# A change to a kernel

A Trainium2 kernel in raw Bass. Each change is traced through the code before it is run; then its result is given, and at the end why.

## The inputs

The reference program's inputs, by name, type and shape:

~~~text
x: float32 [4, 512, 1024]
ctx_4096: float32 [4, 64, 1024]
mask_BxS2_ik0: int32 [4, 64]
L0_xattn_lora_B: float32 [8, 1024, 64]
L0_xattn_router_W: float32 [8, 1024]
L0_xattn_router_b: float32 [8]
L1_xattn_Wq: float32 [1024, 1024]
L1_xattn_bq: float32 [1024]
L1_xattn_Wk: float32 [1024, 1024]
L1_xattn_bk: float32 [1024]
L1_xattn_Wv: float32 [1024, 1024]
L1_xattn_bv: float32 [1024]
L1_xattn_Wo: float32 [1024, 1024]
L1_xattn_bo: float32 [1024]
L1_xattn_ln_g: float32 [1024]
L1_xattn_ln_b: float32 [1024]
~~~

## The kernel

This version passes the check below. Parts that the changes do not touch are left out, as marked.

~~~python
from contextlib import ExitStack
import concourse.bass as bass
from concourse import mybir
F32 = mybir.dt.float32
F32R = mybir.dt.float32r
I32 = mybir.dt.int32
U8 = mybir.dt.uint8
ALU = mybir.AluOpType
ACT = mybir.ActivationFunctionType
AX_X = mybir.AxisListType.X
P = 128
NB = 4
TOK = 512
TT = TOK // P
H = 1024
HALF = H // 2
KC = H // P
NH = 32
HD = H // NH
HPC = P // HD
V = 64
# ... lines 22 to 28 stand in the diff
LORA_SCALE = 32.0 / R
FAR = 3.0e38
# ... lines 31 to 33 left out
CTX_PARTS = (slice(0, 1), slice(1, 2), slice(2, 4), slice(4, 8))
U = 256
TU = U // P
UNITS = NB * TOK // U
CHUNKS = UNITS * KC
TILES = NB * TOK // P
GROUPS = 2 * TILES
# ... lines 41 to 47 stand in the diff
AT_B = AT_ACT + 32768
AT_X = AT_B + 32768
AT_U = AT_X + 16384
AT_U_SB = AT_U + 16384
AT_SIGN = AT_U_SB + 4096
AT_FINITE = AT_SIGN + 8192
AT_H_T = AT_FINITE + 1024
AT_HN = AT_H_T + 6144
# ... lines 56 to 62 stand in the diff
       + [("V", k) for k in range(KC)] + [("Q", k) for k in Q_FIRST])
PLACE = {what: n for n, what in enumerate(SEQ)}
# ... lines 65 to 67 left out
def slot_of(what, k):
    return k if what == "Q" or (what == "V" and k < 2) else 5 + k % 3
def leave(i, g, part):
    return [("exit_high", i, g, part), ("exit_low", i, g, part)]
# ... lines 72 to 77 stand in the diff
    out += [("half", 0, 0), ("context_in", 0), ("half", 0, 1), ("keys", 0)]
    for n in range(1, HALVED):
# ... lines 80 to 99 stand in the diff
        for n, k in enumerate(Q_FIRST if i == 0 else range(KC)):
            out += [("query", i, 0, k)] + beside[i].get(n, [])
            if i == NB - 1 and n == 1:
                return out
        out += leave(i, 0, 0) + leave(i, 0, 1)
# ... lines 105 to 116 stand in the diff
        out += [("query", i, 1, KC - 1)] + leave(i, 1, 0) + [held]
        if late:
# ... lines 119 to 122 left out
def second_phase():
    last = NB - 1
    left = {s: [("query", last, 0, s + 2)] for s in range(6)}
    left[0] += [("flush", last, KC - 1)]
    left[4] += [("exit_high", last, 0, 0)]
    left[5] += [("exit_low", last, 0, 0)] + leave(last, 0, 1)
# ... lines 129 to 135 left out
def run(stages):
    for what, *index in first_phase() + [("zero",)] + second_phase():
        if what in stages:
            stages[what](*index)
# ... lines 140 to 144 left out
def wait(eng, sem, value):
    if value > 0:
        eng.wait_ge(sem, value)
# ... lines 148 to 150 left out
def xattn_kernel(nc, xT, ctxT, mask, BT, rW, rb, WqT, WkT, WvT, biases, WoT, ln_g, ln_b, out):
    x_v = xT.rearrange("b (k p) t -> b k p t", p=P)
# ... lines 153 to 157 left out
    k_d = nc.dram_tensor("keys", (2, NB, P, KC, V), F32, kind="Internal").ap()
    v_d = nc.dram_tensor("values", (2, NB * V, H), F32, kind="Internal").ap()
# ... lines 160 to 162 left out
    v_heads = v_d.rearrange("l (b v) (c g s d) -> l b g s v c d", v=V, g=2, s=2, d=HD)
    out_v = out.rearrange("b (t p) n -> (b t) p n", p=P)
    with ExitStack() as ctx:
        def sb(name, shape, dt=F32):
            return ctx.enter_context(nc.sbuf_tensor(name, shape, dt))
        def at(name, shape, offset, dt=F32):
            return nc.alloc_sbuf_tensor_at(name, shape, dt, offset=offset)
        def sem(name):
            return ctx.enter_context(nc.semaphore(name))
        ident = sb("ident", [P, P])
        bias_c = sb("bias_c", [P, 4, KC])
        bq_c, bk_c, bv_c, bo_c = (bias_c[:, k, :] for k in range(4))
        rw_c = sb("rw_c", [P, KC, NR])
        eps_c = sb("eps_c", [P, 1])
        mask_f = sb("mask_f", [P, NB, V])
# ... lines 178 to 189 stand in the diff
        stats = sb("stats", [P, 2, 6])
        last_stats = sb("last_stats", [P, 4, 6])
        mv = sb("mv", [P, 2])
        log_var = sb("log_var", [P, 1])
        guess = sb("guess", [P, 1])
        nudge = sb("nudge", [P, 1])
        rstd = sb("rstd", [P, 1])
        offset = sb("offset", [P, 1])
        assert nc.sbuf_base <= BASE
        w_hi = at("w_hi", [P, KC, H], AT_W_HI, F32R)
        w_lo = at("w_lo", [P, KC, H], AT_W_LO, F32R)
        act_hi = at("act_hi", [P, KC, TOK], AT_ACT, F32R)
        act_lo = at("act_lo", [P, KC, TOK], AT_ACT + 16384, F32R)
        b_hi = at("b_hi", [P, RC, H], AT_B, F32R)
        b_lo = at("b_lo", [P, RC, H], AT_B + 16384, F32R)
# ... lines 205 to 226 stand in the diff
        vbd = at("vbd", [P, KC, 2, P], AT_B + 16384, F32R)
        cx_raw = [at(f"cx_raw{k}", [P, 2, U], AT_B + 24576 + 2048 * k) for k in range(2)]
# ... lines 229 to 232 left out
        s_sb = [at(f"s_sb{k}", [P, TU * HPC, V], AT_U + 2048 * k) for k in range(4)]
        p_hi = [at(f"p_hi{k}", [P, 2, U], AT_U + 8192 + 2048 * k, F32R) for k in range(2)]
        p_lo = [at(f"p_lo{k}", [P, 2, U], AT_U + 12288 + 2048 * k, F32R) for k in range(2)]
        qb = [at(f"qb{k}", [P, 2, U], AT_U_SB + 2048 * k, F32R) for k in range(4)]
        wo_at = [(AT_STAGE, AT_STAGE + 4096), (AT_SIGN + 4096, AT_FINITE)] + [
# ... lines 238 to 242 left out
        lb_b = at("lb_b", [P, H], AT_QS + 4096)
        ps = ctx.enter_context(nc.psum_tensor("ps", [P, 8, 512], F32))
# ... lines 245 to 258 stand in the diff
        half_in = [[sem(f"half_in{n}{half}") for half in range(2)] for n in range(HALVED)]
        half_hi, half_lo = sem("half_hi"), sem("half_lo")
        stage_hi, stage_lo = sem("stage_hi"), sem("stage_lo")
        ctxhi_done, ctxlo_done, a_step, mask_step = sem("ctxhi_done"), sem("ctxlo_done"), sem("a_step"), sem("mask_step")
        k_mm, k_bank, k_copied, v_mm = sem("k_mm"), sem("k_bank"), sem("k_copied"), sem("v_mm")
# ... lines 264 to 271 stand in the diff
        h_shifted, hn_copied = sem("h_shifted"), sem("hn_copied")
        hn_stored = [sem(f"hn_stored{k}") for k in range(2)]
# ... lines 274 to 293 left out
        gain_done, out_ready = sem("gain_done"), sem("out_ready")
        last_gain, last_out = sem("last_gain"), sem("last_out")
# ... lines 296 to 301 stand in the diff
        def tile_at(s, c_tile, shift):
            return 2 * (s // KC - shift) + c_tile
        block = ctx.enter_context(nc.Block())
        @block.sync
        def _(sp):
# ... lines 307 to 313 left out
                    load_weight(BEHIND[n])
            def load_half(n, half):
# ... lines 316 to 322 stand in the diff
            load_context(0)
            load_half(0, 1)
# ... lines 325 to 331 left out
            sp.dma_start(rw_c[:], rW).then_inc(rw_in, 16)
            for c in range(KC):
                load_x(0, c)
            load_weight(5)
# ... lines 336 to 341 stand in the diff
                    load_behind(n)
            def split(n):
                load_behind(n)
            def key_parts(b):
                sp.wait_ge(klo_done, b + 1)
                for l, part in enumerate((k_hi[b][:], k_lo[:, b, :, :])):
                    sp.dma_start(k_d[l, b], part.bitcast(F32)).then_inc(k_stored, 16)
            def values_out():
# ... lines 350 to 355 left out
            def rows(i, c):
# ... lines 357 to 366 left out
            def flush(i, c):
# ... lines 368 to 381 left out
            def output_weight_in():
# ... lines 383 to 399 left out
            def load_keys(b, half, cs):
                for l in range(2):
                    for j in range(HPC if b or l == 0 else 0):
                        rows = slice(HD * j, HD * j + HD)
                        sp.dma_start(kbd[l][rows, j, cs, :].bitcast(F32), k_d[l, b, rows, cs, :]).then_inc(k_in[half], 16)
            def load_values(b, half):
                cs = slice(4 * half, 4 * half + 4)
# ... lines 407 to 412 left out
            def load_q(n):
                u, c = n // KC, n % KC
                a = KC * (u // 2) + c
                wait(sp, s_mm, n - 3)
                sp.wait_ge(q_stored[a % 4], 16 * (a // 4 + 1))
                sp.dma_start(qb[n % 4][:].bitcast(F32), q_d[u // 2, c, :, :, U * (u % 2):U * (u % 2) + U]).then_inc(q_in[n % 4], 16)
            def zero():
# ... lines 420 to 426 stand in the diff
                load_keys(0, 0, slice(0, KC))
# ... lines 428 to 430 left out
            def load_res(n):
                wait(sp, out_stored[n % 4], 16 * (n // 4))
                sp.dma_start(z_sb[n % 4][:], h_tiles[n]).then_inc(res_in[n % 4], 16)
            def store_out(n):
# ... lines 435 to 437 left out
                else:
                    for half in range(2):
                        cols = slice(half * HALF, (half + 1) * HALF)
                        sp.wait_ge(last_out, half + 1)
                        sp.dma_start(out_v[n, :, cols], z_sb[n % 4][:, cols]).then_inc(out_stored[n % 4], 16)
            def step(s):
# ... lines 444 to 489 left out
        def _(pe):
            def three(dst, pairs, first=True, last=True):
                n = len(pairs)
                for j, (lh, ll, rh, rl) in enumerate(pairs):
                    pe.matmul(dst, lh, rh, start=(first and j == 0), stop=False)
                    pe.matmul(dst, lh, rl, start=False, stop=False)
                    mm = pe.matmul(dst, ll, rh, start=False, stop=(last and j == n - 1))
                return mm
# ... lines 498 to 500 left out
            def keys(k):
# ... lines 502 to 508 left out
                for side in range(2):
# ... lines 510 to 517 left out
                    elif side == 0:
                        pe.wait_ge(stage_lo, PLACE["K", k] + 1)
                    for c in chunks:
# ... lines 521 to 524 left out
                        mm = pe.matmul(ps_k[c], weight(w_lo, c), ctx_hi[:, k, :], start=False, stop=closes)
                        if closes:
                            mm.then_inc(k_bank, 1)
                if k < KC - 1:
                    mm.then_inc(k_mm, 1)
            def values(k):
                slot = slot_of("V", k)
                pe.wait_ge(stage_lo, PLACE["V", k] + 1)
                for g in range(4):
                    t, cols = g // 2, slice(g % 2 * HALF, (g % 2 + 1) * HALF)
                    if k == 0:
                        pe.wait_ge(k_copied, 2 * g + 2)
                    rows = slice(t * P, (t + 1) * P)
# ... lines 538 to 573 stand in the diff
                    first, last = k == Q_FIRST[0], k == Q_FIRST[-1]
                else:
                    first, last = k == 0, k == KC - 1
                if g == 0:
                    pe.wait_ge(hlo_done, KC * i + k + 1)
                for _, j in exits(i, g, 0) + exits(i, g, 1) if last else enumerate(range(4)):
                    if first:
# ... lines 581 to 584 left out
                    cols = slice((4 * g + j) * P, (4 * g + j + 1) * P)
                    mm = three(ps_q[j], [(w_hi[:, k, cols], w_lo[:, k, cols], act_hi[:, k, :], act_lo[:, k, :])],
                               first=first, last=last)
                    if last:
                        mm.then_inc(q_mm, 1)
                if not last:
                    mm.then_inc(block_mm, 1)
            def pair(n, k):
                for j in range(2):
# ... lines 594 to 596 left out
                    cols = slice(c * P, (c + 1) * P)
                    mm = three(ps_q[2 + j], [(w_hi[:, k, cols], w_lo[:, k, cols], act_hi[:, k, :], act_lo[:, k, :])],
                               first=(k == 0), last=(k == KC - 1))
# ... lines 600 to 603 left out
            def scores(n):
# ... lines 605 to 613 left out
                for t in range(TU):
                    rows = slice(t * P, (t + 1) * P)
                    mm = three(ps_s[c % 2][:, t * HPC * V:(t + 1) * HPC * V].rearrange("p (h v) -> p h v", v=V),
                               [(qb[n % 4][:, 0, rows], qb[n % 4][:, 1, rows], kbd[0][:, :, c, :], kbd[1][:, :, c, :])])
                mm.then_inc(s_mm, 1)
            def p_transposed(n):
# ... lines 620 to 622 left out
                for g in range(2):
                    for t in range(TU):
                        mm = pe.transpose(ps_t[c % 2][:, g, t * P:(t + 1) * P],
# ... lines 626 to 628 left out
            def context(n):
# ... lines 630 to 635 left out
                for g in range(2):
                    pe.matmul(ps_v[c % 2][:, g, :], vbd[:, c, g, :], p_hi[c % 2][:, g, :], start=True, stop=False)
                    mm = pe.matmul(ps_v[c % 2][:, g, :], vbd[:, c, g, :], p_lo[c % 2][:, g, :], start=False, stop=True)
                mm.then_inc(pv_mm, 1)
            def projection(o, part):
# ... lines 641 to 645 left out
                rows, cols = slice(t * P, (t + 1) * P), slice(half * HALF, (half + 1) * HALF)
                for k in range(4 * part, 4 * part + 4):
# ... lines 648 to 651 left out
                    mm = three(ps_o[half], [(cx_hi[u][:, k, rows], cx_lo[u][:, k, rows], wo_hi[k][:, cols], wo_lo[k][:, cols])],
                               first=(k == 0), last=(k == KC - 1))
                if part == 1:
                    mm.then_inc(o_mm, 1)
            def last_projection(quarter):
                u, rows, cols = (UNITS - 1) % 2, slice((TU - 1) * P, TU * P), slice(HALF + quarter * U, HALF + quarter * U + U)
# ... lines 658 to 661 left out
                three((ps_o[1], ps_s[0])[quarter][:, 0:U], [(cx_hi[u][:, k, rows], cx_lo[u][:, k, rows], wo_hi[k][:, cols], wo_lo[k][:, cols])
                                                            for k in range(KC)]).then_inc(o_mm, 1)
            def step(s):
# ... lines 665 to 671 left out
                elif live(o, GROUPS):
# ... lines 673 to 679 stand in the diff
            dve.memset(act_hi[:, 0, :].bitcast(F32), 0.0).then_inc(warm_set, 1)
            def context_in(part):
                ks = CTX_PARTS[part]
                dve.wait_ge(ctxhi_done, part + 1)
                dve.tensor_tensor(ctx_lo[:, ks, :], ctx_t[:, ks, :], ctx_hi[:, ks, :], ALU.subtract).then_inc(ctxlo_done, 1)
            def adapter():
# ... lines 686 to 695 stand in the diff
                dve.wait_ge((half_hi, stage_hi)[side], n + 1)
                dve.tensor_tensor(w_lo[:, s, cols], stage[n][:, cols], w_hi[:, s, cols], ALU.subtract).then_inc((half_lo, stage_lo)[side], 1)
            def split(n):
                dve.wait_ge(stage_hi, n + 1)
                dve.tensor_tensor(split_part({"B": b_lo, "W": w_lo}, n), stage[LANDS[n]][:],
                                  split_part({"B": b_hi, "W": w_hi}, n), ALU.subtract).then_inc(stage_lo, 1)
            def key_parts(b):
                dve.wait_ge(khi_done, b + 1)
                dve.tensor_tensor(k_lo[:, b, :, :], k_full[:, b, :, :], k_hi[b][:], ALU.subtract).then_inc(klo_done, 1)
            def values_out():
                for g in range(4):
                    dve.wait_ge(vhi_done, g + 1)
                    dve.tensor_tensor(kv_sb[g][:, 1, :], ps_q[g], kv_sb[g][:, 0, :], ALU.subtract).then_inc(vlo_done, 1)
            def mask_addend():
                flat = mask_f[:].rearrange("p b v -> p (b v)")
                dve.wait_ge(mask_in, 16)
                dve.tensor_scalar(flat, mask_i[:], 0.0, None, ALU.not_equal).then_inc(mask_step, 1)
                dve.wait_ge(mask_step, 1)
                dve.tensor_reduce(n_set[:], mask_f[:], AX_X, ALU.add).then_inc(mask_step, 1)
                dve.wait_ge(mask_step, 2)
                dve.reciprocal(n_inv[:], n_set[:]).then_inc(mask_step, 1)
                dve.tensor_scalar(flat, mask_i[:], 0.0, FAR, ALU.is_equal, ALU.mult).then_inc(mask_step, 1)
                dve.wait_ge(mask_step, 4)
# ... lines 719 to 749 stand in the diff
            def rows(i, c):
# ... lines 751 to 753 left out
                wait(dve, hn_stored[j % 2], 16 * P // B * (j // 2))
                dve.transpose(hn_sb[j % 2][:, :, m % 2, :], h_t[m % 3][:].rearrange("p (t n) -> p t n", n=B)).then_inc(hn_copied, 1)
            def update(i, c):
                m = KC * i + c
                t_c = x_sb[:, c, :]
                if c:
                    h_low(m - 1)
                dve.wait_ge(up_mm, m + 1)
                dve.scalar_tensor_tensor(t_c, ps_up[c % 2], LORA_SCALE, t_c, ALU.mult, ALU.add).then_inc(t_ready, 1)
                wait(dve, edge_ready, m - 1)
                wait(dve, h_ready, m - 1)
                dve.wait_ge(t_ready, m + 1)
                dve.tensor_scalar(finite[m % 2][:], t_c, 0.0, 0.0, ALU.mult, ALU.is_equal).then_inc(f_ready, 1)
                dve.tensor_scalar(bound[m % 2][:], t_c, EDGE, -EDGE, ALU.min, ALU.max).then_inc(bound_ready, 1)
            def select(i, c):
                m = KC * i + c
                dve.wait_ge(bound_ready, m + 1)
                wait(dve, hn_copied, m - 2)
# ... lines 772 to 776 left out
            def last_low(i):
                h_low(KC * i + KC - 1)
            def flush(i, c):
# ... lines 780 to 854 left out
            def step(s):
# ... lines 856 to 869 left out
                for at_c, n in ((2, tile_at(s, 0, 2)), (6, tile_at(s, 1, 2))):
# ... lines 871 to 877 stand in the diff
            dve.wait_ge(gain_in, 32)
            dve.wait_ge(ag_done, TILES)
            for cols in halves:
                dve.scalar_tensor_tensor(z_sb[3][:, cols], z_sb[3][:, cols], mv[:, 0:1], g_b[:, cols],
                                         ALU.subtract, ALU.mult).then_inc(last_gain, 1)
            dve.wait_ge(last_gain, 2)
            dve.wait_ge(rstd_done, TILES)
            for cols in halves:
                dve.scalar_tensor_tensor(z_sb[3][:, cols], z_sb[3][:, cols], rstd[:, 0:1], lb_b[:, cols],
                                         ALU.mult, ALU.add).then_inc(last_out, 1)
        @block.scalar
        def _(act):
            act.preload_act_table_set("natural_log_exp_and_others")
            def context_in(part):
                ks = CTX_PARTS[part]
                act.wait_ge(ctx_in[part], 16)
                act.activation(ctx_hi[:, ks, :], ctx_t[:, ks, :], ACT.Copy).then_inc(ctxhi_done, 1)
            def half(n, side):
                cols = slice(side * HALF, (side + 1) * HALF)
                act.wait_ge(half_in[n][side], 16)
                wait(act, k_mm, n - 2)
                act.activation(w_hi[:, slot_of("K", n), cols], stage[n][:, cols], ACT.Copy).then_inc((half_hi, stage_hi)[side], 1)
            def split(n):
                what, k = SEQ[n]
                act.wait_ge(stage_in[LANDS[n]], 16 * LANDED[n])
                if what == "K":
                    wait(act, k_mm, k - 2)
                if what == "V" and k in (2, 3):
                    act.wait_ge(k_mm, k + 4)
                if what == "V" and k == 4:
                    act.wait_ge(k_bank, 4)
                if what == "V" and k >= 5:
                    act.wait_ge(v_mm, k - 2)
                if what == "Q" and k < 2:
                    act.wait_ge(v_mm, k + 1)
                if what == "Q" and k in (2, 3):
                    for j in (2 * k - 4, 2 * k - 3):
                        act.wait_ge(v_stored[j], 32)
                if what == "Q" and k >= 4:
                    act.wait_ge(v_mm, KC)
                act.activation(split_part({"B": b_hi, "W": w_hi}, n), stage[LANDS[n]][:], ACT.Copy).then_inc(stage_hi, 1)
            def keys_out():
                act.wait_ge(small_in, 16)
                act.wait_ge(stage_lo, PLACE["B", RC - 1] + 1)
                for c in range(KC):
                    act.wait_ge(k_bank, c // 2 + 1)
                    act.activation(k_full[:, :, c, :], ps_k[c].rearrange("p (b v) -> p b v", v=V), ACT.Identity,
                                   bias=bk_c[:, c:c + 1]).then_inc(k_copied, 1)
# ... lines 926 to 947 stand in the diff
            def flush(i, c):
                if c == KC - 2:
                    add_bias(KC * i + KC - 1)
            def select(i, c):
# ... lines 952 to 954 left out
                if m == KC - 2:
                    values_out()
# ... lines 957 to 961 left out
                act.activation(act_hi[:, c, :], h_t[m % 3][:], ACT.Copy).then_inc(hhi_done, 1)
            def q_high(n, bank, place):
                c = n % KC
                act.wait_ge(q_mm, place + 1)
                wait(act, q_stored[n % 4], 16 * (n // 4))
# ... lines 967 to 979 left out
            def zero():
                act.wait_ge(k_stored, 32 * NB)
                act.wait_ge(zeroed, 2)
                for j in range(HPC):
                    rows = slice(HD * j, HD * j + HD)
# ... lines 985 to 1011 left out
            def inverse_deviation(n):
# ... lines 1013 to 1015 left out
                wait(act, rstd_done, n)
                act.activation(guess[:], log_var[:], ACT.Exp, scale=-0.5).then_inc(guess_done, 1)
# ... lines 1018 to 1023 left out
            def step(s):
# ... lines 1025 to 1033 left out
                for at_c, stage_, n in ((2, inverse_deviation, tile_at(s, 0, 2)), (4, normalise, tile_at(s, 0, 2)),
                                        (6, inverse_deviation, tile_at(s, 1, 2)), (0, normalise, tile_at(s, 1, 3))):
# ... lines 1036 to 1057 stand in the diff
                    pool.memset(z[:].bitcast(F32), 0.0).then_inc(zeroed, 1)
            def normalise_p(n):
                c = n % KC
                pool.wait_ge(inv_done, n + 1)
                pool.tensor_tensor(s_sb[c % 4][:], s_sb[c % 4][:],
                                   s_inv[c % 2][:].unsqueeze(2).to_broadcast([P, TU * HPC, V]), ALU.mult).then_inc(p_ready, 1)
            def subtract_min(n):
# ... lines 1065 to 1067 left out
                pool.tensor_tensor(rest, rest, s_min[c % 2][:, ACT_HEADS:].unsqueeze(2).to_broadcast(
                    [P, TU * HPC - ACT_HEADS, V]), ALU.subtract).then_inc(sub_done, 1)
            def newton(n):
                pool.wait_ge(guess_done, n + 1)
                pool.tensor_scalar(nudge[:], mv[:, 1:2], EPS, guess[:, 0:1], ALU.add, ALU.mult).then_inc(nudge_done, 1)
                pool.wait_ge(nudge_done, 3 * n + 1)
                pool.tensor_scalar(nudge[:], nudge[:], guess[:, 0:1], -0.5, ALU.mult, ALU.mult).then_inc(nudge_done, 1)
                pool.wait_ge(nudge_done, 3 * n + 2)
                pool.tensor_scalar(nudge[:], nudge[:], 1.5, None, ALU.add).then_inc(nudge_done, 1)
                pool.wait_ge(nudge_done, 3 * n + 3)
                wait(pool, norm_done, n)
                pool.tensor_tensor(rstd[:], nudge[:], guess[:], ALU.mult).then_inc(rstd_done, 1)
# ... lines 1080 to 1087 left out
            def gain(n, half):
                cols = slice(half * HALF, (half + 1) * HALF)
# ... lines 1090 to 1092 left out
                pool.tensor_tensor(z_sb[n % 4][:, cols], z_sb[n % 4][:, cols], g_b[:, cols], ALU.mult).then_inc(gain_done, 1)
            def shift(n, half):
                cols = slice(half * HALF, (half + 1) * HALF)
                pool.wait_ge(gain_done, 2 * n + half + 1)
                pool.tensor_tensor(z_sb[n % 4][:, cols], z_sb[n % 4][:, cols], lb_b[:, cols], ALU.add).then_inc(out_ready, 1)
            def step(s):
# ... lines 1099 to 1108 left out
                for at_c, stage_, n, half in (
# ... lines 1110 to 1113 left out
                    if c == at_c and live(n, TILES - 1):
# ... lines 1115 to 1121 stand in the diff
    import concourse.bacc as bacc
    from concourse.bass_utils import run_bass_kernel_spmd
# ... lines 1124 to 1126 left out
    def by_blocks(a):
        a = np.asarray(a)
        return a.reshape(*a.shape[:-1], P // B, KC, B).swapaxes(-3, -2).reshape(a.shape)
    def by_halves(a):
        return np.asarray(a).reshape(KC, 2, P // 2)[:, ::-1].reshape(H)
    arrays = {
        "xT": lay(by_blocks(x), 0, 2, 1),
        "ctxT": lay(by_blocks(ctx_4096).reshape(NB * V, H), 1, 0),
        "mask": lay(mask_BxS2_ik0),
        "BT": lay(by_blocks(np.asarray(L0_xattn_lora_B).swapaxes(1, 2))).reshape(NR * R, H),
        "rW": lay(by_blocks(L0_xattn_router_W).reshape(NR, KC, P), 2, 1, 0), "rb": lay(L0_xattn_router_b),
# ... lines 1138 to 1149 left out
~~~

## The check

Each version is built for the chip and then run in the instruction-level simulator with its race detector on. The run must end, and the outputs must be finite and agree with the reference within bounds. A version can fail by a data race, a semaphore race, a deadlock, NaN or inf, wrong values, a read of memory that it has not written, or a refusal by the build. The simulator fills memory that was never written with NaN and refuses most reads of bytes that still belong to an earlier tile.

## Change 1, to the kernel above

~~~diff
--- before.py
+++ after.py
@@ -22,7 +22,9 @@
 R = 64
 NR = 8
 RC = NR * R // P
-LOG = R + NR
+LOW = R - NR
+QUAD = slice(96, 128)
+ROUTER = R + LOW - QUAD.start
 B = 32
 BLOCKS = TOK // B
 SCALE = float(HD) ** -0.5
@@ -41,7 +43,7 @@
 STEPS = CHUNKS + 22
 ACT_HEADS = 4
 EXPS = ACT_HEADS + 1
-BASE = 6144
+BASE = 4608
 AT_W_HI = BASE
 AT_W_LO = AT_W_HI + 32768
 AT_ACT = AT_W_LO + 32768
@@ -56,7 +58,7 @@
 AT_QS = AT_HN + 8192
 AT_STAGE = AT_QS + 8192
 AT_A_RHS = AT_STAGE + 16384
-AT_WO_SB = AT_A_RHS + 2304
+AT_WO_SB = AT_A_RHS + 4096
 Q_FIRST = (0, 1, 5, 4, 6, 7, 2, 3)
 HALVED = 4
 SEQ = ([("K", k) for k in range(KC)] + [("B", k) for k in range(RC)]
@@ -72,6 +74,8 @@
 def first_phase():
     def split(what, *ks):
         return [("split", PLACE[what, k]) for k in ks]
+    def tokens(i, *ks):
+        return [("tokens", i, k) for k in ks]
     def up(i, c, between=(), ahead=()):
         return ([("rows", i, c - 2)] if c >= 2 else []) + [*ahead, ("update", i, c), *between, ("select", i, c)]
     out = []
@@ -80,20 +84,23 @@
         out += [("context_in", n)] if n < HALVED - 1 else []
         out += [("half", n, 0), ("half", n, 1), ("keys", n)]
     out += [("context_in", HALVED - 1)]
-    out += split("K", 4) + [("adapter",), ("keys", 4)] + split("K", 5, 6, 7) + split("B", 0, 1)
-    out += [("route", 0), ("keys", 5)] + split("B", 2, 3) + [("keys", 6), ("expand", 0, 0)] + split("V", 0)
-    out += [("keys", 7), ("keys_out",), ("expand", 0, 1)] + split("V", 1) + [("values", 0)] + split("V", 2) + [("mask_in",)]
+    out += split("K", 4) + [("adapter",), ("keys", 4)] + tokens(0, *range(KC)) + split("K", 5, 6)
+    out += [("route", 0), ("keys", 5)] + split("K", 7) + split("B", 0, 1) + [("keys", 6)] + split("B", 2, 3)
+    out += [("keys", 7), ("keys_out",), ("expand", 0)] + split("V", 0, 1) + [("values", 0)] + split("V", 2)
     for c in range(KC - 1):
         out += up(0, c, split("V", c + 3) if c + 3 < KC else split("Q", c + 3 - KC)) + [("values", c + 1)]
     out += [("values_out",)] + up(0, 7, split("Q", 5, 4))
-    beside = {0: {1: [("last_low", 0)] + split("Q", 6, 7) + [("flush", 0, 6), ("key_parts", 0)], 2: [("flush", 0, 7), ("key_parts", 1)],
-                  3: split("Q", 2) + [("mask",), ("key_parts", 2)], 4: split("Q", 3) + [("key_parts", 3)], 5: [("route", 1)]}}
+    beside = {0: {0: [("mask_in",)],
+                  1: [("last_low", 0)] + split("Q", 6, 7) + [("flush", 0, 6), ("key_parts", 0)], 2: [("flush", 0, 7), ("key_parts", 1)],
+                  3: split("Q", 2) + [("mask",), ("key_parts", 2)], 4: split("Q", 3) + tokens(1, 0, 1, 2),
+                  5: [("key_parts", 3)] + tokens(1, 3, 4, 5), 6: tokens(1, 6, 7) + [("route", 1)]}}
     for i in range(1, NB):
         beside[i] = {n: [("last_low", i)] * (n == 1) + [("flush", i, 5 + n)] * (n in (1, 2)) for n in range(KC)}
         if i < NB - 1:
-            beside[i][3] += [("route", i + 1)]
-            beside[i][5] += [("expand", i + 1, 0)]
-            beside[i][6] += [("expand", i + 1, 1)]
+            beside[i][1] += tokens(i + 1, 0, 1, 2)
+            beside[i][2] += tokens(i + 1, 3, 4, 5)
+            beside[i][3] += tokens(i + 1, 6, 7) + [("route", i + 1)]
+            beside[i][5] += [("expand", i + 1)]
             for n in range(KC - 1):
                 beside[i][n] += [("output_weight", KC * (i - 1) + n)]
     for i in range(NB):
@@ -105,12 +112,10 @@
         if 0 < i < NB - 1:
             out += [("output_weight", KC * i - 1)]
         late = 1 if i == 0 else 0
-        if i == 0:
-            out += [("expand", 1, 0)]
         for k in range(KC - 1):
             out += [("query", i, 1, k)]
             if k == 0 and i == 0:
-                out += [("expand", 1, 1), ("output_weight_in",)]
+                out += [("expand", 1), ("output_weight_in",)]
             if k >= late:
                 out += up(i + 1, k - late)
         held = out.pop()
@@ -178,12 +183,10 @@
         n_set = sb("n_set", [P, NB])
         n_inv = sb("n_inv", [P, NB])
         rb_b = sb("rb_b", [P, NR])
-        a_sb = sb("a_sb", [P, TT, R])
-        lg = sb("lg", [P, TT, NR])
-        lg_max = sb("lg_max", [P, TT])
-        lg_sum = sb("lg_sum", [P, TT])
-        lg_inv = sb("lg_inv", [P, TT])
-        w_sb = sb("w_sb", [P, TT, NR])
+        lg_max = sb("lg_max", [P, BLOCKS])
+        lg_sum = sb("lg_sum", [P, BLOCKS])
+        lg_inv = sb("lg_inv", [P, BLOCKS])
+        choose = sb("choose", [P, P], F32R)
         s_min = [sb(f"s_min{k}", [P, TU * HPC]) for k in range(2)]
         s_sum = [sb(f"s_sum{k}", [P, TU * HPC]) for k in range(2)]
         s_inv = [sb(f"s_inv{k}", [P, TU * HPC]) for k in range(2)]
@@ -205,22 +208,32 @@
         x_sb = at("x_sb", [P, KC, TOK], AT_X)
         u_hi = at("u_hi", [P, RC, TOK], AT_U, F32R)
         u_lo = at("u_lo", [P, RC, TOK], AT_U + 8192, F32R)
-        u_sb = [at(f"u_sb{k}", [P, NR, R], AT_U_SB + 2048 * k) for k in range(2)]
+        u_f = [at(f"u_f{k}", [P, TOK], AT_U_SB + 2048 * k) for k in range(2)]
+        x_hi = [at(f"x_hi{k}", [P, TOK], AT_U + 4096 * k, F32R) for k in range(3)]
+        x_lo = [at(f"x_lo{k}", [P, TOK], AT_U + 4096 * k + 2048, F32R) for k in range(3)]
+        w_rows = at("w_rows", [P, TOK], AT_U + 12288, F32R)
+        a_t = at("a_t", [P, TOK], AT_U + 14336)
+        lg = at("lg", [P, BLOCKS, NR], AT_U)
+        w_split = at("w_split", [P, BLOCKS, RC, 4], AT_U + 2048, F32R)
+        lg_blocks = at("lg_blocks", [P, BLOCKS, B], AT_U_SB)
+        w_blocks = at("w_blocks", [P, BLOCKS, B], AT_U_SB + 2048)
+        w_turned = at("w_turned", [P, TOK], AT_U_SB)
         bound = [at(f"bound{k}", [P, TOK], AT_SIGN + 2048 * k) for k in range(2)]
         finite = [at(f"finite{k}", [P, TOK], AT_FINITE + 512 * k, U8) for k in range(2)]
         h_t = [at(f"h_t{k}", [P, TOK], AT_H_T + 2048 * k) for k in range(3)]
         hn_sb = [at(f"hn_sb{k}", [P, BLOCKS, 2, B], AT_HN + 4096 * k) for k in range(2)]
         q_sb = [at(f"q_sb{k}", [P, 2, TOK], AT_QS + 4096 * k if k < 2 else AT_STAGE + 4096 * k, F32R) for k in range(4)]
         stage = [at(f"stage{k}", [P, H], AT_STAGE + 4096 * k if k < 4 else AT_QS + 4096 * (k - 4)) for k in range(6)]
-        a_rhs = at("a_rhs", [P, KC, LOG], AT_A_RHS)
+        a_w = [at("a_w0", [P, KC, P], AT_A_RHS, F32R), at("a_w1", [P, KC, P], AT_SIGN + 4096, F32R)]
+        a_sum = at("a_sum", [P, KC, R], AT_U_SB)
         ctx_t = at("ctx_t", [P, KC, NB * V], AT_U)
         ctx_hi = at("ctx_hi", [P, KC, NB * V], AT_W_HI + 3 * 4096, F32R)
         ctx_lo = at("ctx_lo", [P, KC, NB * V], AT_W_LO + 3 * 4096, F32R)
         kv_sb = [at(f"kv_sb{k}", [P, 2, HALF], (AT_W_HI, AT_W_LO)[k % 2] + (2 + k // 2) * 4096, F32R) for k in range(4)]
         k_full = at("k_full", [P, NB, KC, V], AT_QS)
         k_lo = at("k_lo", [P, NB, KC, V], AT_QS, F32R)
-        k_hi = [at(f"k_hi{k}", [P, KC, V], (AT_WO_SB if k < 2 else AT_SIGN + 4096) + 2048 * (k % 2), F32R) for k in range(NB)]
-        mask_i = at("mask_i", [P, NB * V], AT_SIGN + 6144, I32)
+        k_hi = [at(f"k_hi{k}", [P, KC, V], AT_WO_SB + 2048 * (k % 2), F32R) for k in range(NB)]
+        mask_i = at("mask_i", [P, NB * V], AT_U_SB, I32)
         wo_raw = [at(f"wo_raw{k}", [P, HALF], AT_STAGE + 2048 * k) for k in range(2)]
         wo_sb = [at(f"wo_sb{k}", [P, 2, HALF], (AT_STAGE + 4096, AT_WO_SB)[k], F32R) for k in range(2)]
         kbd = [at(f"kbd{n}", [P, HPC, KC, V], AT_B + 8192 * k, F32R) for k, n in enumerate(("_hi", "_lo"))]
@@ -245,14 +258,15 @@
         ps_q = [ps[:, k, :] for k in range(4)]
         ps_k = [ps[:, c // 2, c % 2 * U:(c % 2 + 1) * U] for c in range(KC)]
         ps_up = [ps[:, 4, :], ps[:, 5, :]]
-        ps_u = [ps[:, 7, :], ps[:, 6, :]]
-        ps_al = ps[:, 7, 0:TT * LOG].rearrange("p (t n) -> p t n", t=TT)
+        ps_u = [ps[:, k, :] for k in (6, 7, 4, 5)]
+        ps_a = ps[:, 7, :]
         ps_v = [ps[:, k, :].rearrange("p (g n) -> p g n", g=2) for k in range(2)]
         ps_o = [ps[:, 2, :], ps[:, 3, :]]
         ps_s = [ps[:, 4, :], ps[:, 5, :]]
         ps_t = [ps[:, 6, :].rearrange("p (g n) -> p g n", g=2), ps[:, 7, :].rearrange("p (g n) -> p g n", g=2)]
         ident_set, ident_ready, warm_set = sem("ident_set"), sem("ident_ready"), sem("warm_set")
-        small_in, mask_in, x_in = sem("small_in"), sem("mask_in"), sem("x_in")
+        small_in, mask_in = sem("small_in"), sem("mask_in")
+        x_in = [sem(f"x_in{c}") for c in range(KC)]
         rw_in, rb_in = sem("rw_in"), sem("rb_in")
         ctx_in = [sem(f"ctx_in{k}") for k in range(len(CTX_PARTS))]
         stage_in = [sem(f"stage_in{k}") for k in range(6)]
@@ -264,8 +278,10 @@
         khi_done, klo_done, k_stored = sem("khi_done"), sem("klo_done"), sem("k_stored")
         vhi_done, vlo_done = sem("vhi_done"), sem("vlo_done")
         v_stored = [sem(f"v_stored{k}") for k in range(4)]
-        al_mm, route, route_exp = sem("al_mm"), sem("route"), sem("route_exp")
-        u_ready, ut_mm, uhi_done, ulo_done = sem("u_ready"), sem("ut_mm"), sem("uhi_done"), sem("ulo_done")
+        a_clear, choose_ready = sem("a_clear"), sem("choose_ready")
+        xhi_done, xlo_done, a_mm, a_copied = sem("xhi_done"), sem("xlo_done"), sem("a_mm"), sem("a_copied")
+        route, route_exp, w_ready, w_mm = sem("route"), sem("route_exp"), sem("w_ready"), sem("w_mm")
+        u_made, uhi_done, ulo_done = sem("u_made"), sem("uhi_done"), sem("ulo_done")
         up_mm, t_ready, f_ready = sem("up_mm"), sem("t_ready"), sem("f_ready")
         bound_ready, edge_ready, h_ready = sem("bound_ready"), sem("edge_ready"), sem("h_ready")
         hhi_done, hlo_done = sem("hhi_done"), sem("hlo_done")
@@ -296,6 +312,7 @@
         res_in = [sem(f"res_in{k}") for k in range(4)]
         out_stored = [sem(f"out_stored{k}") for k in range(4)]
         ALL = NB * KC
+        ROUTE = 16
         def split_part(both, n):
             what, k = SEQ[n]
             return both["B"][:, k, :] if what == "B" else both["W"][:, slot_of(what, k), :]
@@ -316,7 +333,7 @@
                 cols = slice(half * HALF, (half + 1) * HALF)
                 sp.dma_start(stage[n][:, cols], w_v["K"][n][:, cols]).then_inc(half_in[n][half], 16)
             def load_x(i, c):
-                sp.dma_start(x_sb[:, c, :], x_v[i, c]).then_inc(x_in, 16)
+                sp.dma_start(x_sb[:, c, :], x_v[i, c]).then_inc(x_in[c], 16)
             def load_context(part):
                 sp.dma_start(ctx_t[:, CTX_PARTS[part], :], ctx_v[:, CTX_PARTS[part], :]).then_inc(ctx_in[part], 16)
             load_half(0, 0)
@@ -336,6 +353,7 @@
             sp.dma_start(rb_b[:], rb.unsqueeze(0).to_broadcast([P, NR])).then_inc(rb_in, 16)
             sp.dma_start(bias_c[:], biases).then_inc(small_in, 16)
             def mask_load():
+                sp.wait_ge(ulo_done, RC)
                 sp.dma_start(mask_i[:], mask.rearrange("b v -> (b v)").unsqueeze(0).to_broadcast([P, NB * V])).then_inc(mask_in, 16)
             def half(n, side):
                 if side:
@@ -420,7 +438,7 @@
                 sp.wait_ge(k_stored, 32 * NB)
                 for k in range(4):
                     sp.wait_ge(v_stored[k], 32)
-                sp.wait_ge(ut_mm, TT * NB)
+                sp.wait_ge(ulo_done, RC * NB)
                 for n in range(2):
                     load_q(n)
                 sp.wait_ge(zeroed, 1)
@@ -538,36 +556,36 @@
                     mm = three(ps_q[g], [(ctx_hi[:, k, rows], ctx_lo[:, k, rows], w_hi[:, slot, cols], w_lo[:, slot, cols])],
                                first=(k == 0), last=(k == KC - 1))
                 mm.then_inc(v_mm, 1)
-            def a_and_logits(i):
+            def tokens(i, k):
+                x_h, x_l = x_hi[k % 3][:], x_lo[k % 3][:]
+                if k == 0:
+                    if i == 0:
+                        pe.wait_ge(a_step, 8)
+                    wait(pe, u_made, RC * i)
+                pe.wait_ge(xlo_done, KC * i + k + 1)
+                pe.matmul(ps_a, a_w[0][:, k, :], x_h, start=(k == 0), stop=False)
+                pe.matmul(ps_a, a_w[0][:, k, :], x_l, start=False, stop=False)
+                pe.matmul(ps_a, a_w[1][:, k, :], x_h, start=False, stop=(k == KC - 1)).then_inc(a_mm, 1)
+            def expand(i):
                 if i == 0:
-                    pe.wait_ge(a_step, 4)
-                    pe.wait_ge(ident_ready, 1)
-                pe.wait_ge(x_in, 16 * KC * (i + 1))
-                wait(pe, ulo_done, TT * i)
-                for t in range(TT):
-                    for k in range(KC):
-                        mm = pe.matmul(ps_al[:, t, :], x_sb[:, k, t * P:(t + 1) * P], a_rhs[:, k, :],
-                                       start=(k == 0), stop=(k == KC - 1))
-                mm.then_inc(al_mm, 1)
-            def expand(i, e):
-                for t in (2 * e, 2 * e + 1):
-                    pe.wait_ge(u_ready, TT * i + t + 1)
-                    if t >= 2:
-                        pe.wait_ge(ulo_done, TT * i + t - 1)
-                    for j in range(RC):
-                        mm = pe.transpose(ps_u[t % 2][:, j * P:(j + 1) * P],
-                                          u_sb[t % 2][:].rearrange("p n r -> p (n r)")[:, j * P:(j + 1) * P], ident[:])
-                    mm.then_inc(ut_mm, 1)
+                    pe.wait_ge(choose_ready, 2 * RC)
+                pe.wait_ge(w_ready, i + 1)
+                wait(pe, t_ready, KC * i)
+                for j in range(RC):
+                    rows = slice(B * j, B * j + 4)
+                    pe.matmul(ps_u[j], choose[rows, :], w_rows[rows, :], start=True, stop=True).then_inc(w_mm, 1)
             def update(i, c):
                 m = KC * i + c
                 if m == 0:
                     pe.wait_ge(stage_lo, PLACE["B", RC - 1] + 1)
-                if c == 0:
-                    pe.wait_ge(ulo_done, TT * (i + 1))
                 wait(pe, t_ready, m - 1)
                 cols = slice(c * P, (c + 1) * P)
-                three(ps_up[c % 2], [(b_hi[:, j, cols], b_lo[:, j, cols], u_hi[:, j, :], u_lo[:, j, :])
-                                     for j in range(RC)]).then_inc(up_mm, 1)
+                for j in range(RC):
+                    if c == 0:
+                        pe.wait_ge(ulo_done, RC * i + j + 1)
+                    mm = three(ps_up[c % 2], [(b_hi[:, j, cols], b_lo[:, j, cols], u_hi[:, j, :], u_lo[:, j, :])],
+                               first=(j == 0), last=(j == RC - 1))
+                mm.then_inc(up_mm, 1)
             def query(i, g, k):
                 if i == 0 and g == 0:
                     pe.wait_ge(stage_lo, PLACE["Q", k] + 1)
@@ -673,7 +691,7 @@
                     projection(o, part)
                 if live(s - 6, CHUNKS):
                     context(s - 6)
-            run({"keys": keys, "values": values, "route": a_and_logits, "expand": expand, "update": update,
+            run({"keys": keys, "values": values, "tokens": tokens, "expand": expand, "update": update,
                  "query": query, "pair": pair, "step": step})
         @block.vector
         def _(dve):
@@ -686,10 +704,17 @@
                 for n in range(3):
                     if n >= 1:
                         dve.wait_ge(a_step, n)
-                    dve.tensor_tensor(a_rhs[:, :, 0:R], ctx_t[:, :, 0:R] if n == 0 else a_rhs[:, :, 0:R],
+                    dve.tensor_tensor(a_sum[:], ctx_t[:, :, 0:R] if n == 0 else a_sum[:],
                                       ctx_t[:, :, (n + 1) * R:(n + 2) * R], ALU.add).then_inc(a_step, 1)
+                dve.wait_ge(a_step, 3)
+                dve.tensor_copy(a_w[0][:, :, 0:R], a_sum[:]).then_inc(a_step, 1)
                 dve.wait_ge(rw_in, 16)
-                dve.tensor_copy(a_rhs[:, :, R:LOG], rw_c[:]).then_inc(a_step, 1)
+                dve.tensor_copy(a_w[0][:, :, R + LOW:P], rw_c[:]).then_inc(a_step, 1)
+                dve.wait_ge(a_step, 5)
+                dve.wait_ge(a_clear, 1)
+                dve.tensor_tensor(a_w[0][:, :, R:R + LOW], a_sum[:, :, 0:LOW], a_w[0][:, :, 0:LOW], ALU.subtract).then_inc(a_step, 1)
+                dve.tensor_tensor(a_w[1][:, :, LOW:R], a_sum[:, :, LOW:R], a_w[0][:, :, LOW:R], ALU.subtract).then_inc(a_step, 1)
+                dve.tensor_tensor(a_w[1][:, :, R + LOW:P], rw_c[:], a_w[0][:, :, R + LOW:P], ALU.subtract).then_inc(a_step, 1)
             def half(n, side):
                 cols = slice(side * HALF, (side + 1) * HALF)
                 s = slot_of("K", n)
@@ -719,31 +744,55 @@
                 dve.tensor_scalar(n_set[:], n_inv[:], 0.0, None, ALU.mult).then_inc(mask_step, 1)
                 dve.wait_ge(mask_step, 5)
                 dve.tensor_tensor(mask_f[:], mask_f[:], n_set[:].unsqueeze(2).to_broadcast([P, NB, V]), ALU.add).then_inc(mask_step, 1)
+            def tokens(i, k):
+                if i == 0:
+                    dve.wait_ge(xhi_done, k + 1)
+                    dve.tensor_tensor(x_lo[k % 3][:], x_sb[:, k, :], x_hi[k % 3][:], ALU.subtract).then_inc(xlo_done, 1)
             def router(i):
-                done = 7 * i
-                bc = [P, TT, NR]
+                done = ROUTE * i
+                bc = [QUAD.stop - QUAD.start, BLOCKS, NR]
                 if i == 0:
                     dve.wait_ge(rb_in, 16)
-                dve.wait_ge(al_mm, i + 1)
-                wait(dve, u_ready, TT * i)
-                dve.tensor_tensor(lg[:], ps_al[:, :, R:LOG], rb_b[:].unsqueeze(1).to_broadcast(bc), ALU.add).then_inc(route, 1)
-                dve.tensor_copy(a_sb[:], ps_al[:, :, 0:R]).then_inc(route, 1)
-                dve.wait_ge(route, done + 2)
-                dve.tensor_reduce(lg_max[:], lg[:], AX_X, ALU.max).then_inc(route, 1)
+                dve.wait_ge(a_clear, i + 2)
+                dve.wait_ge(a_copied, i + 1)
+                dve.transpose(lg_blocks[QUAD], a_t[QUAD].rearrange("p (t n) -> p t n", n=B)).then_inc(route, 1)
+                dve.tensor_tensor(a_t[0:LOW, :], a_t[0:LOW, :], a_t[R:R + LOW, :], ALU.add).then_inc(route, 1)
+                dve.wait_ge(route, done + 1)
+                dve.tensor_tensor(lg[QUAD], lg_blocks[QUAD, :, ROUTER:ROUTER + NR], rb_b[QUAD].unsqueeze(1).to_broadcast(bc),
+                                  ALU.add).then_inc(route, 1)
                 dve.wait_ge(route, done + 3)
-                dve.tensor_tensor(lg[:], lg[:], lg_max[:].unsqueeze(2).to_broadcast(bc), ALU.subtract).then_inc(route, 1)
+                dve.tensor_reduce(lg_max[QUAD], lg[QUAD], AX_X, ALU.max).then_inc(route, 1)
+                dve.wait_ge(route, done + 4)
+                dve.tensor_tensor(lg[QUAD], lg[QUAD], lg_max[QUAD].unsqueeze(2).to_broadcast(bc), ALU.subtract).then_inc(route, 1)
+                dve.tensor_copy(a_t[R:P, :], a_t[0:R, :]).then_inc(route, 1)
                 dve.wait_ge(route_exp, i + 1)
-                dve.tensor_reduce(lg_sum[:], lg[:], AX_X, ALU.add).then_inc(route, 1)
-                dve.wait_ge(route, done + 5)
-                dve.reciprocal(lg_inv[:], lg_sum[:]).then_inc(route, 1)
-                dve.wait_ge(route, done + 6)
-                dve.tensor_tensor(w_sb[:], lg[:], lg_inv[:].unsqueeze(2).to_broadcast(bc), ALU.mult).then_inc(route, 1)
-            def expand(i, e):
-                for t in (2 * e, 2 * e + 1):
-                    dve.wait_ge(uhi_done, TT * i + t + 1)
-                    cols = slice(t * P, (t + 1) * P)
-                    dve.tensor_tensor(u_lo[:, :, cols], ps_u[t % 2].rearrange("p (j n) -> p j n", j=RC),
-                                      u_hi[:, :, cols], ALU.subtract).then_inc(ulo_done, 1)
+                dve.tensor_reduce(lg_sum[QUAD], lg[QUAD], AX_X, ALU.add).then_inc(route, 1)
+                dve.wait_ge(route, done + 7)
+                dve.reciprocal(lg_inv[QUAD], lg_sum[QUAD]).then_inc(route, 1)
+                dve.wait_ge(route, done + 8)
+                dve.tensor_tensor(lg[QUAD], lg[QUAD], lg_inv[QUAD].unsqueeze(2).to_broadcast(bc), ALU.mult).then_inc(route, 1)
+                dve.wait_ge(route, done + 9)
+                weights = lg[QUAD].rearrange("p t (j s) -> p t j s", s=2)
+                dve.tensor_copy(w_split[QUAD, :, :, 0:2], weights).then_inc(route, 1)
+                dve.wait_ge(route, done + 10)
+                dve.tensor_tensor(w_split[QUAD, :, :, 2:4], weights, w_split[QUAD, :, :, 0:2], ALU.subtract).then_inc(route, 1)
+                dve.wait_ge(route, done + 11)
+                for j in range(RC):
+                    dve.tensor_copy(w_blocks[B * j:B * j + B, :, 0:4], w_split[QUAD, :, j, :]).then_inc(route, 1)
+                dve.wait_ge(route, done + 15)
+                dve.transpose(w_turned[:].rearrange("p (t n) -> p t n", n=B), w_blocks[:]).then_inc(route, 1)
+            def expand(i):
+                def low(j):
+                    dve.wait_ge(uhi_done, RC * i + j + 1)
+                    dve.tensor_tensor(u_lo[:, j, :], u_f[j % 2][:], u_hi[:, j, :], ALU.subtract).then_inc(ulo_done, 1)
+                for j in range(RC):
+                    if j >= 2:
+                        low(j - 2)
+                        dve.wait_ge(ulo_done, RC * i + j - 1)
+                    dve.wait_ge(w_mm, RC * i + (j + 1 if j < 2 else RC))
+                    dve.tensor_tensor(u_f[j % 2][:], ps_u[j], a_t[:], ALU.mult).then_inc(u_made, 1)
+                low(2)
+                low(3)
             def h_low(m):
                 dve.wait_ge(hhi_done, m + 1)
                 dve.tensor_tensor(act_lo[:, m % KC, :], h_t[m % 3][:], act_hi[:, m % KC, :], ALU.subtract).then_inc(hlo_done, 1)
@@ -871,7 +920,8 @@
                     if c == at_c and live(n, TILES):
                         moments(n)
             run({"context_in": context_in, "adapter": adapter, "half": half, "split": split, "key_parts": key_parts,
-                 "values_out": values_out, "mask": mask_addend, "route": router, "expand": expand, "rows": rows, "update": update,
+                 "values_out": values_out, "mask": mask_addend, "tokens": tokens, "route": router,
+                 "expand": expand, "rows": rows, "update": update,
                  "select": select, "last_low": last_low, "flush": flush, "exit_low": exit_low, "pair_out": pair_out,
                  "output_weight": output_weight, "step": step})
             halves = [slice(0, HALF), slice(HALF, H)]
@@ -926,22 +976,32 @@
             def key_parts(b):
                 if b == 0:
                     act.wait_ge(k_copied, KC)
-                if b == NB - 1:
-                    act.wait_ge(mask_step, 4)
+                if b >= 2:
+                    act.wait_ge(k_stored, 32 * b)
                 act.activation(k_hi[b][:], k_full[:, b, :, :], ACT.Copy).then_inc(khi_done, 1)
             def values_out():
                 act.wait_ge(v_mm, KC)
                 for g in range(4):
                     act.activation(kv_sb[g][:, 0, :], ps_q[g], ACT.Copy).then_inc(vhi_done, 1)
+            def tokens(i, k):
+                if i == 0 and k == 0:
+                    act.wait_ge(a_step, 3)
+                act.wait_ge(x_in[k], 16 * (i + 1))
+                wait(act, up_mm, KC * i)
+                if k >= 3:
+                    act.wait_ge(a_mm, KC * i + k - 2)
+                act.activation(x_hi[k % 3][:], x_sb[:, k, :], ACT.Copy).then_inc(xhi_done, 1)
             def router_exp(i):
-                act.wait_ge(route, 7 * i + 4)
-                act.activation(lg[:], lg[:], ACT.Exp).then_inc(route_exp, 1)
-            def expand(i, e):
-                wait(act, up_mm, KC * i)
-                for t in (2 * e, 2 * e + 1):
-                    act.wait_ge(ut_mm, TT * i + t + 1)
-                    act.activation(u_hi[:, :, t * P:(t + 1) * P], ps_u[t % 2].rearrange("p (j n) -> p j n", j=RC),
-                                   ACT.Copy).then_inc(uhi_done, 1)
+                act.wait_ge(a_mm, KC * (i + 1))
+                act.activation(a_t[:], ps_a, ACT.Copy).then_inc(a_copied, 1)
+                act.wait_ge(route, ROUTE * i + 5)
+                act.activation(lg[QUAD], lg[QUAD], ACT.Exp).then_inc(route_exp, 1)
+                act.wait_ge(route, ROUTE * (i + 1))
+                act.activation(w_rows[:], w_turned[:], ACT.Copy).then_inc(w_ready, 1)
+            def expand(i):
+                for j in range(RC):
+                    act.wait_ge(u_made, RC * i + j + 1)
+                    act.activation(u_hi[:, j, :], u_f[j % 2][:], ACT.Copy).then_inc(uhi_done, 1)
             def add_bias(m):
                 act.wait_ge(hlo_done, m + 1)
                 act.activation(h_t[m % 3][:], h_t[m % 3][:], ACT.Identity, bias=bo_c[:, m % KC:m % KC + 1]).then_inc(h_shifted, 1)
@@ -1036,22 +1096,31 @@
                     if c == at_c and live(n, TILES):
                         stage_(n)
             run({"context_in": context_in, "half": half, "split": split, "keys_out": keys_out, "key_parts": key_parts,
-                 "route": router_exp,
+                 "tokens": tokens, "route": router_exp,
                  "expand": expand, "select": select, "flush": flush, "exit_high": exit_high, "pair_out": pair_out,
                  "output_weight": output_weight, "zero": zero, "step": step})
         @block.gpsimd
         def _(pool):
             pool.memset(ident[:], 0.0).then_inc(ident_set, 1)
             pool.memset(eps_c[:], EPS).then_inc(ident_set, 1)
+            pool.memset(a_w[1][:].bitcast(F32), 0.0).then_inc(a_clear, 1)
+            pool.memset(w_blocks[:], 0.0).then_inc(a_clear, 1)
             pool.wait_ge(ident_set, 2)
             pool.affine_select(out=ident[:], in_=ident[:], compare_op=ALU.not_equal, fill=1.0, base=0,
                                pattern=[[-1, P]], channel_multiplier=1).then_inc(ident_ready, 1)
-            def expand(i, e):
-                for t in (2 * e, 2 * e + 1):
-                    pool.wait_ge(route, 7 * (i + 1))
-                    wait(pool, ut_mm, TT * i + t - 1)
-                    pool.tensor_tensor(u_sb[t % 2][:], a_sb[:, t, :].unsqueeze(1).to_broadcast([P, NR, R]),
-                                       w_sb[:, t, :].unsqueeze(2).to_broadcast([P, NR, R]), ALU.mult).then_inc(u_ready, 1)
+            pool.wait_ge(ident_ready, 1)
+            for j in range(RC):
+                for s in range(2):
+                    rows, high, low = slice(B * j, B * j + B), B * j + s, B * j + 2 + s
+                    pool.tensor_tensor(choose[rows, R * s:R * s + R], ident[rows, high:high + 1].to_broadcast([B, R]),
+                                       ident[rows, low:low + 1].to_broadcast([B, R]), ALU.add).then_inc(choose_ready, 1)
+            def tokens(i, k):
+                if i and k == 0:
+                    pool.wait_ge(ulo_done, RC * i)
+                    pool.memset(w_blocks[:], 0.0).then_inc(a_clear, 1)
+                if i:
+                    pool.wait_ge(xhi_done, KC * i + k + 1)
+                    pool.tensor_tensor(x_lo[k % 3][:], x_sb[:, k, :], x_hi[k % 3][:], ALU.subtract).then_inc(xlo_done, 1)
             def zero():
                 pool.wait_ge(bound_ready, ALL)
                 for z in (kbd[0], kbd[1], vbd):
@@ -1115,7 +1184,7 @@
                         stage_(n, half)
                 if c != 6 and live(s - 7, CHUNKS):
                     ctx_low(s - 7)
-            run({"expand": expand, "zero": zero, "step": step})
+            run({"tokens": tokens, "zero": zero, "step": step})
 def kernel(x, ctx_4096, mask_BxS2_ik0, L0_xattn_lora_B, L0_xattn_router_W, L0_xattn_router_b, L1_xattn_Wq, L1_xattn_bq,
            L1_xattn_Wk, L1_xattn_bk, L1_xattn_Wv, L1_xattn_bv, L1_xattn_Wo, L1_xattn_bo, L1_xattn_ln_g, L1_xattn_ln_b):
     import numpy as np
~~~

### Trace

1. The diff, hunk by hunk.
 - Constants: LOW = 56, QUAD = 96..128, ROUTER = 64+56-96 = 24. BASE drops from 6144 to 4608, and the a_rhs room grows from 2304 to 4096.
 - Stage list: `tokens(i, k)` is new and `expand` becomes one stage. `mask_in`, `route`, and `key_parts(3)` move.
 - SBUF: a_sb, lg, w_sb, u_sb, a_rhs go. choose, u_f, x_hi, x_lo, w_rows, a_t, lg, w_split, lg_blocks, w_blocks, w_turned, a_w and a_sum arrive. k_hi[2..3] and mask_i move.
 - PSUM: ps_u takes banks 6, 7, 4, 5, and ps_a takes bank 7.
 - Semaphores: x_in is split per chunk. a_clear, choose_ready, xhi/xlo_done, a_mm, a_copied, w_ready, w_mm and u_made are new.
 - SP: mask_load waits `ulo_done`, as does zero.
 - PE, DVE, ACT, Pool: tokens, router, expand and adapter are rewritten, key_parts gains a k_stored wait, and PE update waits per j.

2. Space. W_HI 4608, W_LO 37376, ACT 70144, B 102912, X 135680, U 152064, U_SB 168448, SIGN 172544, FINITE 180736, H_T 181760, HN 187904, QS 196096, STAGE 204288, A_RHS 220672, WO_SB 224768.
 wo_sb[1] takes 4096 and ends at 228864. The old end was 228608, and the active size is 229376. The passing code already lies above the scratch reserve, so the new end fits under the same bound by 512 bytes.
 Small tensors: 512+128+256+4+1024 = 1924; n_set, n_inv, rb_b 64; lg_* 192; choose 512; s_* 192; stats 48, last_stats 96, mv 8, five scalars 20. The total is 3056 plus padding, under 4608.

3. Adapter count. Three sums give a_step 3, the copy gives 4, and the router copy gives 5. After waiting for 5 and a_clear 1, three subtractions give 8. PE waits `a_step, 8`.
 Columns 0:56 and 64:120 of a_w[1] are read by PE. Pool's `memset(a_w[1]...)` wrote them, and a_clear closes that. Every column of a_w[0] is written: 0:64, 64:120, 120:128.

4. tokens ring. x_hi[k%3] is rewritten at k = 3 after `a_mm` 8i+1, at k = 4 after 8i+2, and at k = 7 after 8i+5. Each is the completion of chunk k-3. x_lo is written only after xhi_done, so it inherits the order.
 For batch i > 0, x_hi[0] lies over u_hi, and `wait(act, up_mm, KC * i)` closes that. For i = 0 it lies over ctx_t. ACT waits a_step 3, which follows the adapter's last ctx_t read, and ctx_lo precedes it on DVE.
 Bank 7 is rewritten by tokens(i+1) after `u_made` 4(i+1). That closes.

5. Router counts. Batch 0: transpose 1, add 2, lg 3, max 4, subtract 5, copy 6, sum 7, reciprocal 8, multiply 9, copy 10, low 11, four copies 15, transpose 16. ROUTE = 16 agrees. ACT's Exp waits 5, and w_turned is read at 16.
 w_turned overlays lg_blocks, whose read is increment 3. w_blocks columns 4:32 come from Pool's memset under a_clear. `lg_blocks[QUAD]` column 24+n is a_t row 120+n, which is the router.

6. Operand legality of the new DVE lines. `dve.transpose(lg_blocks[QUAD], a_t[QUAD]...)` starts both operands at 96. `dve.tensor_copy(a_t[R:P, :], a_t[0:R, :])` has one input.
 The line between them is `dve.tensor_tensor(a_t[0:LOW, :], a_t[0:LOW, :], a_t[R:R + LOW, :], ALU.add)`. Its two inputs are both in SBUF. One starts at partition 0 (quadrant 0) and the other at 64 (quadrant 2). Is this allowed?
 The Trainium skill, "VectorE: DVE Perf Modes", states that the compiler back end compares the start partitions of a tensor_tensor's SBUF inputs and refuses the instruction with NCC_IBIR297 when they differ. It also names such an instruction as one half of a possible hang.
 Neither input is PSUM: a_t is `at("a_t", [P, TOK], AT_U + 14336)`. The slices are not reordered, so the starts are 0 and 64. Nothing in the code avoids the rule.

7. Other two-input lines. Pool's choose reads ident twice at 32j. w_split and weights both start at 96, and `rb_b[QUAD]` matches lg at 96. `u_f[j % 2][:] = ps_u[j] * a_t` has one PSUM input and one SBUF input. Step 6's line is the only mismatch found.

8. expand on PE. `choose[rows, :]` and `w_rows[rows, :]` both start at 32j, a legal row tile, and each j has its own bank. choose is complete under choose_ready 8 = 2·RC. Banks 4 and 5 wait `t_ready` 8i, the last reads of ps_up.

9. update(i, 0) against ps_u[2], which is also bank 4. PE's first matmul into ps_up[0] waits only `ulo_done` 4i+1. DVE order is: multiply 0, multiply 1, low(0) giving ulo_done 4i+1, then multiply 2 reading bank 4. Does anything else order them?
 For i = 0, values(0) waits stage_lo of V0, which DVE issues after its expand. For i = 2 and 3, the queries of group 1 follow DVE exits that come after expand, though the lines with that wait are left out.
 For i = 1 the stages run expand(1), query(0,1,1), update(1,0). Query(0,1,1) has g = 1 and k = 1, so it enters neither `if g == 0` nor `if first`. update(1,0) waits t_ready 7 and ulo_done 5. The read that gives u_made 7 is issued after ulo_done 5, so PE's start=True write and DVE's read of bank 4 are unordered. This is a data race in the printed lines.

10. k_hi and mask. k_hi[2] waits k_stored 64 and k_hi[3] waits 96. At those points only 64 and 96 have been issued, so each wait means all of them landed.
 mask_i at U_SB waits ulo_done 4, after both u_f readers. The next writer of those bytes is router(1) on DVE, after mask_addend on the same queue with its mask_step waits. wo_sb[1] over k_hi[3] depends on lines left out.

11. Weighing. Two faults stand. The add with SBUF inputs starting at 0 and 64 is independent of any schedule and is met while the kernel is built for the chip. The bank 4 race at update(1,0) is met only once the simulator runs. The forecast is a refusal by the build, with the data race as what would appear if the build let the add through.

Verdict before the run: the build refuses it (chance of passing: 7 in 100).

### Result

The version failed with a data race.

~~~text
PsumBankConflict: PSUM bank conflict (core 0): DVE READ(ps) and the earlier PE WRITE(ps) both use PSUM bank 4, partitions 0-31, and nothing orders them: the earlier instruction is PE instruction #568 and engine DVE is only synchronized with PE instructions through #555.
Prior Instruction I-1613 :  PE Matmult wait:S[ulo_done]>=5 out=[dt.float32@ps_set+2048:[[4096, 128], [1, 512]]] in=[dt.float32r@u_hi_56_set:[[2048, 128], [1, 512]], dt.float32r@b_hi_53_set:[[4096, 128], [1, 128]]] start_tensor_calc=True stop_tensor_calc=False tile_size=(128, 128) tile_position=(0, 0) 
Current Instruction I-5370 : DVE TensorTensor wait:S[w_mm]>=8 out=[dt.float32@u_f0_58_set:[[512, 128], [1, 512]]] in=[dt.float32@ps_set+2048:[[4096, 128], [1, 512]], dt.float32@a_t_67_set:[[512, 128], [1, 512]]] op=AluOpType.mult  update:S[u_made]++1
~~~

## Trying a fix

Step 9 found this: the prior PE Matmult, waiting ulo_done>=5, is update(1, 0) writing bank 4, and the current DVE TensorTensor is expand(1)'s third multiply reading ps_u[2]. PE must wait for u_made RC * i + 3 before its first write there.

~~~diff
--- before.py
+++ after.py
@@ -580,4 +580,6 @@
                     pe.wait_ge(stage_lo, PLACE["B", RC - 1] + 1)
                 wait(pe, t_ready, m - 1)
+                if c == 0:
+                    pe.wait_ge(u_made, RC * i + 3)
                 cols = slice(c * P, (c + 1) * P)
                 for j in range(RC):
~~~

The third multiply of expand(i) raises u_made to 4i+3, so PE now writes bank 4 after that read. That multiply needs only w_mm from the earlier expand, so no cycle forms. Bank 5 is safe: update(i, 0) waits ulo_done 4i+4 before update(i, 1). The run reached the simulator, so the build took the add. Reuse of k_hi[3]'s bytes by wo_sb[1] rests on left-out lines and remains the main risk. Chance of passing: 80 in 100.

The patched version passed the check.

The run confirms that the wait on `u_made` orders PE's first write of bank 4 after the third multiply's read; the patched version was not run on a chip. The multiply needs more than the `w_mm` that the try names: it also waits for `ulo_done` 4i+1, and `low(0)` before it waits for `uhi_done` 4i+1. ACT and DVE raise these without waiting for `update(i, 0)`, so there is still no cycle. This is a cure. It gives up only the overlap of that multiply with the start of `update(i, 0)`. Waiting there for `ulo_done` of the whole group would also serve, at the cost of the per-`j` waits. The forecast's risk about `wo_sb[1]` rested on left-out lines, and the check reported no fault there.

## Why change 1 failed

The deciding rule comes from the check's message and from the Trainium skill's page on PSUM: accesses of two engines to one bank and quadrant must be ordered. A count raised before a read does not order a write after that read.

Before the change, `ps_u` used only banks 7 and 6, and `update` waited for the whole group's `ulo_done` before its first matmul. On a chip the pair can collide (status 1004, wrong reads), or DVE can read the update's sums. That was not run.

The trace in hindsight. Step 9 found the reported race exactly; step 11 ranked it second. The error is in step 11, where it says that the add is met while the kernel is built for the chip. It carried the NCC_IBIR297 refusal, which step 6 quotes from the skill page for `a_t[0:LOW, :], a_t[0:LOW, :], a_t[R:R + LOW, :]`, over to this check's build. The failing version was built and reached the simulator, and the patched version keeps the same line. The page speaks of the compiler back end.

Step 6 left the possible hang open. By the skill's model, the next DVE instruction reads and writes from partition 96, so it is held, which closes that risk for this pair. Step 11 should have put the race first: its whole argument stood in printed lines.

To carry over. When one wait for a whole group is split into per-item waits, check for each bank or buffer the waiter overwrites whether its last reader comes before the first count now accepted, or is ordered before the overwrite in another way. A refusal that the skill page states for an add like this one does not by itself predict that this check's build refuses it.
